# Rebalancing attention heads and gated selection between the Vector engine and GpSimd, with Gs moved into Y and the gate logits moved to another PSUM bank

A Trainium2 kernel in raw Bass, reviewed for correctness before it was run.

## The reference

~~~python
import numpy as np
import jax
import jax.numpy as jnp
def _softmax(x, axis=-1):
    return jax.nn.softmax(x, axis=axis)
def _gelu(x):
    return jax.nn.gelu(x, approximate=True)
def _silu(x):
    return jax.nn.silu(x)
def _sigmoid(x):
    return jax.nn.sigmoid(x)
def _layernorm(x, axis=-1, eps=1e-05):
    m = jnp.mean(x, axis=axis, keepdims=True)
    v = jnp.var(x, axis=axis, keepdims=True)
    return (x - m) / jnp.sqrt(v + eps)
def _scatter_add(tgt, idx, src, axis=0):
    return tgt.at[idx].add(src)
def _segment_sum(src, seg, n):
    return jax.ops.segment_sum(src, seg, n)
kernel_name = 'mk_flamingo_gated_d1_seqx_r4_f3299b'
def setup_inputs(seed: int=0):
    np.random.seed(seed)
    _w = jnp.asarray
    def _rec_inputs():
        import jax
        import jax.numpy as jnp
        _rk = jax.random.key(seed)
        x = -0.0003929 + 0.9999 * jax.random.normal(jax.random.fold_in(_rk, 1), (16, 256, 256), jnp.float32)
        _lenS = 256 - jax.random.randint(jax.random.fold_in(_rk, 7), (16,), 0, max(1, 256 // 4) + 1, jnp.int32)
        _lenS2 = 256 - jax.random.randint(jax.random.fold_in(_rk, 8), (16,), 0, max(1, 256 // 4) + 1, jnp.int32)
        _ctx_1024P = jax.random.normal(jax.random.fold_in(_rk, 11), (16, 16, 256), jnp.float32)
        _ctx_1024c = jax.random.dirichlet(jax.random.fold_in(_rk, 511), 0.3 * jnp.ones((16,), jnp.float32), (16, 256))
        _ctx_1024t = jnp.einsum('bsk,bkd->bsd', _ctx_1024c, _ctx_1024P)
        _ctx_1024t = _ctx_1024t * jax.lax.rsqrt(jnp.mean(jnp.square(_ctx_1024t)) + 1e-12) * 0.953939
        ctx_1024 = 2.81802e-05 + 1.00001 * (_ctx_1024t + 0.3 * jax.random.normal(jax.random.fold_in(_rk, 611), (16, 256, 256), jnp.float32))
        _g = jax.random.normal(jax.random.fold_in(_rk, 9001), (2, 1), jnp.float32)
        _g = jnp.sign(_g) * jnp.maximum(jnp.abs(_g), 1.0) + (_g == 0) * 1.0
        g_xattn = _g[0]
        g_ffn = _g[1]
        return (x, ctx_1024, g_xattn, g_ffn)
    x, ctx_1024, g_xattn, g_ffn = _rec_inputs()
    def _L0_xattn_setup():
        import jax, jax.numpy as jnp
        import numpy as np
        key = jax.random.key(seed)
        ks = jax.random.split(key, 6)
        B, S, D, H = (4, 1024, 256, 16)
        q = jax.random.normal(ks[0], (B, S, D), dtype=jnp.float32)
        encoder_output = jax.random.normal(ks[1], (B, S, D), dtype=jnp.float32)
        W_kv = jax.random.normal(ks[2], (2 * D, D), dtype=jnp.float32) * 0.02
        b_kv = jax.random.normal(ks[3], (2 * D,), dtype=jnp.float32) * 0.02
        W_out = jax.random.normal(ks[4], (D, D), dtype=jnp.float32) * 0.02
        b_out = jax.random.normal(ks[5], (D,), dtype=jnp.float32) * 0.02
        return {'q': q, 'encoder_output': encoder_output, 'W_kv': W_kv, 'b_kv': b_kv, 'W_out': W_out, 'b_out': b_out, 'heads': H}
    _L0_xattn_all = _L0_xattn_setup()
    _L0_xattn_in = {k: v for k, v in _L0_xattn_all.items() if k in ('W_kv', 'b_kv', 'W_out', 'b_out')}
    del _L0_xattn_all
    def _L0_ffn_setup():
        import jax, jax.numpy as jnp
        import numpy as np
        NUM_EXPERTS = 8
        EXPERT_CAPACITY = 2.0
        DIM = 256
        HIDDEN_DIM = 1024
        key = jax.random.key(seed)
        k_x, k_g, k_w1, k_w2 = jax.random.split(key, 4)
        n, t, d, f, e = (8, 256, DIM, HIDDEN_DIM, NUM_EXPERTS)
        x = jax.random.normal(k_x, (n, t, d), dtype=jnp.float32)
        gate_w = jax.random.normal(k_g, (e, d), dtype=jnp.float32) * 0.02
        w1 = jax.random.normal(k_w1, (e, d, f), dtype=jnp.float32) * 0.02
        w2 = jax.random.normal(k_w2, (e, f, d), dtype=jnp.float32) * 0.02
        return {'x': x, 'gate_w': gate_w, 'w1': w1, 'w2': w2}
    _L0_ffn_all = _L0_ffn_setup()
    _L0_ffn_in = {k: v for k, v in _L0_ffn_all.items() if k in ('gate_w', 'w1', 'w2')}
    del _L0_ffn_all
    return {'x': x, 'ctx_1024': ctx_1024, 'g_xattn': g_xattn, 'g_ffn': g_ffn, 'L0_xattn_W_kv': _L0_xattn_in['W_kv'], 'L0_xattn_b_kv': _L0_xattn_in['b_kv'], 'L0_xattn_W_out': _L0_xattn_in['W_out'], 'L0_xattn_b_out': _L0_xattn_in['b_out'], 'L0_ffn_gate_w': _L0_ffn_in['gate_w'], 'L0_ffn_w1': _L0_ffn_in['w1'], 'L0_ffn_w2': _L0_ffn_in['w2']}
def reference(x, ctx_1024, g_xattn, g_ffn, L0_xattn_W_kv, L0_xattn_b_kv, L0_xattn_W_out, L0_xattn_b_out, L0_ffn_gate_w, L0_ffn_w1, L0_ffn_w2):
    import jax
    import jax.numpy as jnp
    def _L0_xattn_ref(q, encoder_output, W_kv, b_kv, W_out, b_out, heads):
        import jax, jax.numpy as jnp
        import numpy as np
        B, S, D = q.shape
        d_k = D // heads
        kv = (encoder_output @ W_kv.T + b_kv).reshape(B, S, heads, d_k, 2)
        k = kv[..., 0]
        v = kv[..., 1]
        qh = q.reshape(B, S, heads, d_k)
        scale = jnp.sqrt(jnp.float32(d_k))
        scores = jnp.einsum('bshd,bstd->bsht', qh, k) / scale
        attn = jax.nn.softmax(scores, axis=-1)
        context = jnp.einsum('bsht,bstd->bshd', attn, v).reshape(B, S, D)
        return context @ W_out.T + b_out
    def _L0_ffn_ref(x, gate_w, w1, w2):
        import jax, jax.numpy as jnp
        import numpy as np
        NUM_EXPERTS = 8
        EXPERT_CAPACITY = 2.0
        DIM = 256
        HIDDEN_DIM = 1024
        n, t, d = x.shape
        e = gate_w.shape[0]
        k = int(EXPERT_CAPACITY * t / e)
        scores = jnp.einsum('ntd,ed->nte', x, gate_w)
        probs = jax.nn.softmax(scores, axis=-1)
        g, m = jax.lax.top_k(probs.transpose(0, 2, 1), k)
        batch_idx = jnp.arange(n)[:, None, None]
        xin = x[batch_idx, m]
        h = jnp.einsum('nekd,edf->nekf', xin, w1)
        h = jax.nn.gelu(h, approximate=False)
        h = jnp.einsum('nekf,efd->nekd', h, w2)
        out_tok = g[..., None] * h
        out = jnp.zeros((n, t, d), dtype=x.dtype).at[batch_idx, m].add(out_tok)
        return out
    x = x + jnp.tanh(g_xattn[0]) * _L0_xattn_ref(_layernorm(x, axis=-1), ctx_1024, L0_xattn_W_kv, L0_xattn_b_kv, L0_xattn_W_out, L0_xattn_b_out, 16)
    x = x + jnp.tanh(g_ffn[0]) * _L0_ffn_ref(_layernorm(x, axis=-1), L0_ffn_gate_w, L0_ffn_w1, L0_ffn_w2)
    return x
_drawn_inputs = setup_inputs
def setup_inputs(seed=0):
    import zlib
    import numpy as np
    out = dict(_drawn_inputs(seed))
    spreads = {}
    factors = {'ctx_1024': 2.744,
     'L0_xattn_W_kv': 2.747,
     'L0_xattn_b_kv': 8.0,
     'L0_xattn_W_out': 2.691,
     'L0_xattn_b_out': 3.543,
     'L0_ffn_gate_w': 3.43,
     'L0_ffn_w1': 3.051,
     'L0_ffn_w2': 2.97}
    for name, (base, spread) in spreads.items():
        noise = np.random.default_rng([zlib.crc32(name.encode()), seed]).standard_normal(out[name].shape)
        drawn = base * np.exp(spread * noise) if base else spread * noise
        out[name] = jnp.asarray(drawn.astype(out[name].dtype))
    for name, factor in factors.items():
        out[name] = (out[name] * factor).astype(out[name].dtype)
    return out
~~~

## The kernel before

This version passed the check below.

Parts that the change does not touch are left out, as marked.

~~~python
from contextlib import ExitStack
import concourse.bass as bass
from concourse import mybir
def flamingo_gated_block_kernel(nc, x, ctx_in, g_xattn, g_ffn, W_kv, b_kv, W_out, b_out, gate_w, w1, w2, out):
    fp32 = mybir.dt.float32
    bf16 = mybir.dt.bfloat16
    f32r = mybir.dt.float32r
    ALU = mybir.AluOpType
    ACT = mybir.ActivationFunctionType
    AX = mybir.AxisListType
    B, T, D = x.shape
    E, _, F = w1.shape
    P = 128
    H = 16
    DK = D // H
    CAP = 2 * T // E
    G = 4
    BG = B // G
    J = T // P
    TG = BG * J
    DC = D // P
    FC = F // P
    EP = E // 2
    HV = 10
    HP = H - HV
    NR = TG + 2
    EPS = 1e-5
    assert 2 * CAP == P and TG == E and BG == 4
    x_t = x.rearrange("b (j p) c -> (b j) p c", p=P)
    c_t = ctx_in.rearrange("b (j p) c -> (b j) p c", p=P)
    o_t = out.rearrange("b (j p) c -> (b j) p c", p=P)
    x2_d = nc.dram_tensor("x2_scratch", [B * J, P, D], fp32).ap()
    Q = 4
    FQ = F // Q
    w1_q = w1.rearrange("e (c p) (q f) -> e q p c f", p=P, q=Q)
    w1x_d = nc.dram_tensor("w1_parts", [E * Q, P, 2, DC, FQ], fp32).ap()
    w2_d = w2.rearrange("e (f p) d -> e p f d", p=P)
    es = ExitStack()
    with es:
        def sb(name, shape, dt=fp32):
            return es.enter_context(nc.sbuf_tensor(name, shape, dt))
        def sb_overlaid(first, second):
            with nc.sbuf_tensor(*first) as one:
                pass
            return one, sb(*second)
        def sem(name):
            return es.enter_context(nc.semaphore(name))
# ... lines 48 to 57 left out
        wkvT = sb("wkvT", [P, DC, 2 * D])
        woT = sb("woT", [P, DC, D])
        gwT = sb("gwT", [P, DC, E])
        bias_b = sb("bias_b", [3, 3 * D], bf16)
        xt = sb("xt", [P, 4, D])
        ct = sb("ct", [P, 2, D])
        ctT = sb("ctT", [P, DC, P])
        q = sb("q", [P, 2, D])
        kvs = sb("kvs", [P, 2, 2 * D])
        prod_v = sb("prod_v", [P, HV * DK * DK])
        prod_p = sb("prod_p", [P, HP * DK * DK])
        wrow = prod_v[:, 0:6 * D].rearrange("p (a c) -> p a c", c=D)
        bias_row = prod_v[0:1, 6 * D:9 * D]
        gwrow = prod_v[0:E, 9 * D:10 * D]
        bias_pc = prod_p[0:1, :].bitcast(bf16)[:, 0:9 * D].rearrange("o (k n) -> o k n", k=3)
        tree_a = sb("tree_a", [P, HP * DK * 8])
        tree_b = sb("tree_b", [P, HP * DK * 4])
        tree_c = sb("tree_c", [P, HP * DK * 2])
        S = sb("S", [P, H * DK])
        Sc = sb("Sc", [P, H * DK])
        mx = sb("mx", [P, H])
        Ex = sb("Ex", [P, H * DK])
        den = sb("den", [P, H])
        rden = sb("rden", [P, H])
# ... lines 82 to 98 left out
        gsum = sb("gsum", [P, J * BG])
        grec = sb("grec", [P, J * BG])
        pr = sb("pr", [P, J, BG, E])
        work, mask, cum = (prod_v[0:BG * E, T * k:T * (k + 1)] for k in range(3))
        top8 = sb("top8", [BG * E, 8])
        spare = sb("spare", [P, 1])
        posm = sb("posm", [P, T])
        posT = sb("posT", [P, J, BG, E])
        Sel, hT = sb_overlaid(("Sel", [P, BG, J, E, CAP], f32r), ("hT", [P, 2, FC, BG * CAP], fp32))
        Gs = sb("Gs", [P, 2, J, E, CAP])
        xin = sb("xin", [P, 2, DC, E, BG, CAP], f32r)
        GT = sb("GT", [P, BG, EP, T])
        w1in, w1s = sb_overlaid(("w1in", [P, Q, 2, DC, FQ], fp32), ("w1s", [P, Q, 2, DC, FQ], f32r))
        w2s = sb("w2s", [P, 2, FC, D])
        ys = sb("ys", [P, 2, 2, D])
        Y = sb("Y", [P, BG, EP, D])
        w1raw = Y
        xr = sb("xr", [P, 4, D])
        bank = [es.enter_context(nc.psum_tensor(f"bank{i}", [P, 512], fp32)) for i in range(8)]
        KV, S0, S1, HB, YB = bank[0:2], bank[2], bank[3], bank[4:6], bank[6:8]
        CB = HB + YB
        setup_loaded, setup_b, gates_tanh = sem("setup_loaded"), sem("setup_b"), sem("gates_tanh")
        ident_ready, consts_ready = sem("ident_ready"), sem("consts_ready")
        setup_t, setup_ev = sem("setup_t"), sem("setup_ev")
        bias_rows, bias_step, bias_moved = sem("bias_rows"), sem("bias_step"), sem("bias_moved")
        mv_set, grec_ready = sem("mv_set"), sem("grec_ready")
        x_loaded, c_loaded = sems("x_loaded", 4), sems("c_loaded", 2)
        ctT_psum, ctT_ready, kv_psum, kvs_ready = sem("ctT_psum"), sem("ctT_ready"), sem("kv_psum"), sem("kvs_ready")
        st_x, st_x2, mv_ready, ve_ready, rs_ready = sem("st_x"), sem("st_x2"), sem("mv_ready"), sem("ve_ready"), sem("rs_ready")
        q_ready, xn_ready = sem("q_ready"), sem("xn_ready")
        xnh_ready, xnl_ready = sem("xnh_ready"), sem("xnl_ready")
        prodv_s, prodp_s, tree_s = sem("prodv_s"), sem("prodp_s"), sem("tree_s")
        Sv_done, Sp_done, mx_done, Sc_ready, E_ready, den_done, rden_done = (
            sem("Sv_done"), sem("Sp_done"), sem("mx_done"), sem("Sc_ready"), sem("E_ready"), sem("den_done"), sem("rden_done"))
        cov_done, cop_done, con_ready = sem("cov_done"), sem("cop_done"), sem("con_ready")
        coT_psum, coT_ready, wo_psum, x2_ready, x2_stored = (
            sem("coT_psum"), sem("coT_ready"), sem("wo_psum"), sem("x2_ready"), sems("x2_stored", 2))
        xnT_psum, xnT_ready, lg_psum, lg_ready = sem("xnT_psum"), sem("xnT_ready"), sem("lg_psum"), sem("lg_ready")
        gstep, gexp_ready, pr_ready, prT_psum, work_ready, found8, removed8, mask_ready, cum_ready, posm_ready = (
            sem("gstep"), sem("gexp_ready"), sem("pr_ready"), sem("prT_psum"), sem("work_ready"), sem("found8"),
            sem("removed8"), sem("mask_ready"), sem("cum_ready"), sem("posm_ready"))
        posT_psum, posT_ready, sel_ready, gs_ready = sem("posT_psum"), sem("posT_ready"), sem("sel_ready"), sem("gs_ready")
        gt_psum, gt_ready, xin_psum, xin_ready = sem("gt_psum"), sem("gt_ready"), sem("xin_psum"), sem("xin_ready")
        w1_loaded, w2_loaded = sems("w1_loaded", Q), sems("w2_loaded", 2)
        raw_loaded, high_made, low_psum, low_made, parts_stored = (
            sems("raw_loaded", Q), sem("high_made"), sem("low_psum"), sem("low_made"), sems("parts_stored", Q))
        minus_ready, w1_ready = sem("minus_ready"), sem("w1_ready")
        h_psum, h_ready, y_psum, y_ready = sem("h_psum"), sem("h_ready"), sem("y_psum"), sem("y_ready")
        y_moved = [sems("y_moved_even", 2), sems("y_moved_odd", 2)]
        comb_psum, fin_ready = sem("comb_psum"), sem("fin_ready")
        xr_loaded, out_stored = sems("xr_loaded", 4), sems("out_stored", 4)
        out_done = sem("out_done")
        block = es.enter_context(nc.Block())
        @block.sync
        def _(sp):
# ... lines 154 to 183 left out
            def move_y(g, e):
                n = g * E + e
                sp.wait_ge(y_ready, 2 * n + 2)
                for beta in range(2):
                    rows = slice(CAP * (e % 2), CAP * (e % 2) + CAP)
                    sp.dma_start(Y[rows, beta:BG:2, e // 2, :], ys[CAP * beta:CAP * beta + CAP, e % 2, :, :]).then_inc(y_moved[e % 2][beta], 16)
            def finish(g):
                for i in range(TG):
# ... lines 192 to 204 left out
            def store_out(g, i):
                t = g * TG + i
                sp.wait_ge(fin_ready, t + 1)
                sp.dma_start(o_t[bass.ds(t, 1)].rearrange("o p c -> p (o c)"), xr[:, i % 4, :]).then_inc(out_stored[i] if i < 4 else out_done, 16)
            sp.dma_start(ct[:, 0, :], c_t[0]).then_inc(c_loaded[0], 16)
            for a in range(DC):
# ... lines 211 to 214 left out
            sp.dma_start(gwrow[:, :], gate_w).then_inc(setup_loaded, 16)
            sp.dma_start(gates[:, 0:1], g_xattn.rearrange("(a n) -> a n", a=1).broadcast_to([P, 1])).then_inc(setup_b, 16)
            sp.dma_start(gates[:, 1:2], g_ffn.rearrange("(a n) -> a n", a=1).broadcast_to([P, 1])).then_inc(setup_b, 16)
            sp.dma_start(con[0:1, 0:D], b_kv.rearrange("(o a n) -> o a n", o=1, a=2)[:, 0, :]).then_inc(setup_b, 16)
            sp.dma_start(co[0:1, 0:D], b_kv.rearrange("(o a n) -> o a n", o=1, a=2)[:, 1, :]).then_inc(setup_b, 16)
            sp.dma_start(bias_row[0:1, 2 * D:3 * D], b_out.rearrange("(o n) -> o n", o=1)).then_inc(setup_b, 16)
            sp.dma_start(xt[:, 0, :], x_t[0]).then_inc(x_loaded[0], 16)
# ... lines 222 to 270 left out
                    if s + 1 < E:
                        load_w2(G - 1, s + 1)
                    move_y(G - 1, s - 1)
            move_y(G - 1, E - 1)
            finish(G - 1)
            for stored in x2_stored:
                sp.wait_ge(stored, 16 * B * J // 2)
        @block.gpsimd
        def _(pool):
            def share(in0, in1, dst, n_tree, done):
                pv = prod_p[:, :].rearrange("p (h a b) -> p h a b", a=DK, b=DK)
                pool.tensor_tensor(pv, in0, in1, ALU.mult).then_inc(prodp_s, 1)
                pool.wait_ge(prodp_s, n_tree + 1)
                src = prod_p[:, :].rearrange("p (r b) -> p r b", b=DK)
                for k, buf in enumerate((tree_a, tree_b, tree_c)):
                    w = DK >> (k + 1)
                    nxt = buf[:, :].rearrange("p (r b) -> p r b", b=w)
                    pool.tensor_tensor(nxt, src[:, :, 0:w], src[:, :, w:2 * w], ALU.add).then_inc(tree_s, 1)
                    pool.wait_ge(tree_s, 3 * n_tree + k + 1)
                    src = nxt
                pool.tensor_tensor(dst.rearrange("p (r b) -> p r b", b=1), src[:, :, 0:1], src[:, :, 1:2], ALU.add).then_inc(done, 1)
            def rsqrt(n):
                pool.wait_ge(ve_ready, n + 1)
                pool.tensor_tensor(rs[:, :], ve[:, :], neg_half[:, :], ALU.pow).then_inc(rs_ready, 1)
            def tile_of(g, i):
                t = g * TG + i
                qi = q[:, i % 2, :].rearrange("p (h d) -> p h d", d=DK)[:, HV:H, :]
                Kv = kvs[:, i % 2, 0:D].rearrange("p (t d) -> p t d", d=DK)
                Vv = kvs[:, i % 2, D:2 * D].rearrange("p (d t) -> p d t", t=DK)
                Ev = Ex[:, :].rearrange("p (h t) -> p h t", t=DK)[:, HV:H, :]
                full = [P, HP, DK, DK]
                pool.wait_ge(q_ready, t + 1)
                pool.wait_ge(kvs_ready, t + 1)
                if not (isinstance(g, int) and g == 0 and i == 0):
                    pool.wait_ge(Sc_ready, t)
                share(Kv.unsqueeze(1).broadcast_to(full), qi.unsqueeze(2).broadcast_to(full),
                      S[:, HV * DK:H * DK], 2 * t, Sp_done)
                rsqrt(NR * g + i + 1)
                pool.wait_ge(E_ready, t + 1)
                if not (isinstance(g, int) and g == 0 and i == 0):
                    pool.wait_ge(con_ready, t)
                share(Vv.unsqueeze(1).broadcast_to(full), Ev.unsqueeze(2).broadcast_to(full),
                      co[:, HV * DK:H * DK], 2 * t + 1, cop_done)
            def attention(g):
                for i in range(TG):
                    tile_of(g, i)
                rsqrt(NR * g + TG + 1)
            def gated_selection(g):
                for b in range(BG):
                    n = g * BG + b
                    pool.wait_ge(sel_ready, n + 1)
                    if b >= 2:
                        pool.wait_ge(gt_psum, J * (n - 1))
                    for j in range(J):
                        ins = pool.tensor_tensor(Gs[:, b % 2, j], Sel[:, b, j].bitcast(fp32), pr[:, j, b, :].unsqueeze(2).broadcast_to([P, E, CAP]), ALU.mult)
                    ins.then_inc(gs_ready, 1)
            pool.iota(iota1[:, :], pattern=[[1, CAP]], base=1, channel_multiplier=0,
                      allow_small_or_imprecise_dtypes=True).then_inc(consts_ready, 1)
            pool.memset(neg_half[:, :], -0.5).then_inc(consts_ready, 1)
            pool.memset(ident[:, :], 0.0).then_inc(ident_ready, 1)
            pool.wait_ge(ident_ready, 1)
            pool.affine_select(out=ident[:, :], in_=ident[:, :], compare_op=ALU.not_equal, fill=1.0,
                               base=0, pattern=[[-1, P]], channel_multiplier=1).then_inc(ident_ready, 1)
            pool.wait_ge(ident_ready, 2)
            pool.tensor_scalar(minus_ident[:, :], ident[:, :], -1.0, None, ALU.mult).then_inc(minus_ready, 1)
            pool.wait_ge(consts_ready, 2)
            rsqrt(0)
            attention(0)
            with pool.Fori(0, G - 1) as g:
                rsqrt(NR * (g + 1))
                gated_selection(g)
                attention(g + 1)
            gated_selection(G - 1)
        @block.vector
        def _(dve):
            def first(g, i=0):
                return isinstance(g, int) and g == 0 and i == 0
            def wait_apart(sem, value):
                dve.wait_ge(sem, value)
                dve.memset(spare[:, :], 0.0)
            def products(in0, in1, dst, n, done):
                pv = prod_v[:, :].rearrange("p (h a b) -> p h a b", a=DK, b=DK)
                dve.tensor_tensor(pv, in0, in1, ALU.mult).then_inc(prodv_s, 1)
                dve.wait_ge(prodv_s, n + 1)
                dve.tensor_reduce(dst, prod_v[:, :].rearrange("p (r b) -> p r b", b=DK), axis=AX.X, op=ALU.add).then_inc(done, 1)
            def stats(g, i_x, i_x2):
                if i_x is not None:
                    t = g * TG + i_x
                    dve.wait_ge(x_loaded[i_x % 4], 16 * (g * (TG // 4) + i_x // 4) + 16)
                    dve.bn_stats(st1[:, :], xt[:, i_x % 4, :]).then_inc(st_x, 1)
                    wait_apart(st_x, t + 1)
                    dve.bn_aggr(mv[:, 0, :], st1[:, :]).then_inc(mv_ready, 1)
                if i_x2 is not None:
                    t = g * TG + i_x2
# ... lines 365 to 368 left out
                done = (TG if i_x is None else i_x + 1) + (0 if i_x2 is None else i_x2 + 1)
                dve.wait_ge(mv_ready, 2 * TG * g + done)
                dve.tensor_scalar(ve[:, :], mv[:, :, 1], EPS, None, ALU.add).then_inc(ve_ready, 1)
            def make_q(g, i):
                dve.tensor_scalar(q[:, i % 2, :], xt[:, i % 4, :], mv[:, 0, 0:1], rs[:, 0:1], ALU.subtract, ALU.mult).then_inc(q_ready, 1)
            def make_xn(g, i):
                if i == 0:
                    dve.wait_ge(xin_psum, 2 * DC * BG * g)
                dve.tensor_scalar(xn[:, i % 2, :], x2[:, i % 2, :], mv[:, 1, 0:1], rs[:, 1:2], ALU.subtract, ALU.mult).then_inc(xn_ready, 1)
            def split_xn(g, i):
                dve.wait_ge(xnh_ready, g * TG + i + 1)
                dve.tensor_tensor(xnl[:, i, :], xn[:, i % 2, :], xnh[:, i, :].bitcast(fp32), ALU.subtract).then_inc(xnl_ready, 1)
            def residual(g, i):
                t = g * TG + i
                dve.wait_ge(wo_psum, t + 1)
                if not (isinstance(g, int) and g == 0 and i < 2):
                    dve.wait_ge(x2_stored[i % 2], 16 * (g * (TG // 2) + i // 2))
                dve.scalar_tensor_tensor(x2[:, i % 2, :], S0[:, 0:D], tanh_g[:, 0:1], xt[:, i % 4, :],
                                         ALU.mult, ALU.add).then_inc(x2_ready, 1)
            def tile_of(g, i):
                t = g * TG + i
                full = [P, HV, DK, DK]
                kvp = KV[i % 2]
                Kp = kvp[:, 0:D].rearrange("p (t d) -> p t d", d=DK)
                Vp = kvp[:, D:2 * D].rearrange("p (d t) -> p d t", t=DK)
                qi = q[:, i % 2, :].rearrange("p (h d) -> p h d", d=DK)[:, 0:HV, :]
                Ev = Ex[:, :].rearrange("p (h t) -> p h t", t=DK)
                dve.wait_ge(kvs_ready, t + 1)
                dve.wait_ge(q_ready, t + 1)
                products(Kp.unsqueeze(1).broadcast_to(full), qi.unsqueeze(2).broadcast_to(full), S[:, 0:HV * DK], 2 * t, Sv_done)
                if i > 0:
                    residual(g, i - 1)
                stats(g, i + 1 if i + 1 < TG else None, i - 1 if i > 0 else None)
                dve.wait_ge(Sp_done, t + 1)
                dve.wait_ge(Sv_done, t + 1)
                Sv = S[:, :].rearrange("p (h t) -> p h t", t=DK)
                dve.reduce_max(mx[:, :], Sv, AX.X).then_inc(mx_done, 1)
                dve.wait_ge(mx_done, t + 1)
                if not first(g, i):
                    dve.wait_ge(E_ready, t)
                dve.tensor_tensor(Sc[:, :].rearrange("p (h t) -> p h t", t=DK), Sv,
                                  mx[:, :].unsqueeze(2).broadcast_to([P, H, DK]), ALU.subtract).then_inc(Sc_ready, 1)
                dve.wait_ge(rs_ready, NR * g + i + 2)
                if i + 1 < TG:
                    if not (isinstance(g, int) and g == 0 and i == 0):
                        dve.wait_ge(cop_done, t)
                    make_q(g, i + 1)
                if i > 0:
                    make_xn(g, i - 1)
                dve.wait_ge(E_ready, t + 1)
                dve.tensor_reduce(den[:, :], Ev, axis=AX.X, op=ALU.add).then_inc(den_done, 1)
                products(Vp.unsqueeze(1).broadcast_to(full), Ev[:, 0:HV, :].unsqueeze(2).broadcast_to(full), co[:, 0:HV * DK], 2 * t + 1, cov_done)
                if i > 0:
                    split_xn(g, i - 1)
                dve.wait_ge(den_done, t + 1)
                dve.reciprocal(rden[:, :], den[:, :]).then_inc(rden_done, 1)
                dve.wait_ge(rden_done, t + 1)
                dve.wait_ge(cop_done, t + 1)
                dve.wait_ge(cov_done, t + 1)
                if not first(g, i):
                    dve.wait_ge(coT_psum, t)
                dve.tensor_tensor(con[:, :].rearrange("p (h d) -> p h d", d=DK), co[:, :].rearrange("p (h d) -> p h d", d=DK),
                                  rden[:, :].unsqueeze(2).broadcast_to([P, H, DK]), ALU.mult).then_inc(con_ready, 1)
            def first_q(g):
                dve.wait_ge(rs_ready, NR * g + 1)
# ... lines 434 to 440 left out
            def gate_softmax(g):
                v8 = lambda m: m[:, :, :, :].rearrange("p j b e -> p (j b) e")
                bc = lambda m: m[:, :].unsqueeze(2).broadcast_to([P, J * BG, E])
                dve.wait_ge(lg_ready, TG * g + TG)
                dve.reduce_max(gmx[:, :], v8(lg), AX.X).then_inc(gstep, 1)
                dve.wait_ge(gstep, 3 * g + 1)
                dve.tensor_tensor(v8(lgs), v8(lg), bc(gmx), ALU.subtract).then_inc(gstep, 1)
                dve.wait_ge(gexp_ready, g + 1)
                dve.reduce_sum(gsum[:, :], v8(pe_), AX.X).then_inc(gstep, 1)
                dve.wait_ge(gstep, 3 * g + 3)
                dve.reciprocal(grec[:, :], gsum[:, :]).then_inc(grec_ready, 1)
                dve.wait_ge(grec_ready, g + 1)
                dve.tensor_tensor(v8(pr), v8(pe_), bc(grec), ALU.mult).then_inc(pr_ready, 1)
            def choose_tokens(g, gl):
                dve.wait_ge(prT_psum, g + 1)
                dve.tensor_copy(work[:, :], S1[0:BG * E, 0:T]).then_inc(work_ready, 1)
                wait_apart(work_ready, g + 1)
                for r in range(CAP // 8):
# ... lines 459 to 466 left out
                dve.wait_ge(mask_ready, g + 1)
                dve.tensor_tensor_scan(cum[:, :], ones_f[0:BG * E, :], mask[:, :], 0.0, ALU.mult, ALU.add).then_inc(cum_ready, 1)
                dve.wait_ge(cum_ready, g + 1)
                dve.tensor_tensor(posm[0:BG * E, :], cum[:, :], mask[:, :], ALU.mult).then_inc(posm_ready, 1)
                if gl is not None:
                    last_sum(gl, TG - 1)
            def last_sum(g, i):
                dve.wait_ge(comb_psum, g * TG + i + 1)
                dve.wait_ge(xr_loaded[i % 4], 16 * (g * (TG // 4) + i // 4) + 16)
                dve.scalar_tensor_tensor(xr[:, i % 4, :], CB[i % 4][:, 0:D], tanh_g[:, 1:2], xr[:, i % 4, :],
                                         ALU.mult, ALU.add).then_inc(fin_ready, 1)
            def selection(g):
                dve.wait_ge(posT_psum, g + 1)
                dve.tensor_copy(posT[:, :, :, :].rearrange("p j b e -> p j (b e)"),
                                S0[:, 0:T].rearrange("p (j n) -> p j n", j=J)[:, :, 0:BG * E]).then_inc(posT_ready, 1)
                dve.wait_ge(posT_ready, g + 1)
                for b in range(BG):
                    for j in range(J):
                        ins = dve.tensor_tensor(Sel[:, b, j], iota1[:, :].unsqueeze(1).broadcast_to([P, E, CAP]),
                                                posT[:, j, b, :].unsqueeze(2).broadcast_to([P, E, CAP]), ALU.is_equal)
                    ins.then_inc(sel_ready, 1)
            dve.memset(ones_f[:, :], 1.0).then_inc(consts_ready, 1)
            dve.memset(ones_b[:, :], 1.0).then_inc(consts_ready, 1)
            dve.memset(posm[:, :], 0.0).then_inc(consts_ready, 1)
            dve.wait_ge(setup_b, 5 * 16)
            for half, row in enumerate((con, co)):
                src = row[0:1, 0:D].rearrange("o (t d two) -> o two t d", d=DK, two=2)
                hk = H // 2
                dve.tensor_copy(bias_row[0:1, D // 2 * half:D // 2 * (half + 1)].rearrange("o (t d) -> o t d", d=DK), src[:, 0])
                dve.tensor_copy(bias_row[0:1, D:2 * D].rearrange("o (d t) -> o t d", t=H)[:, hk * half:hk * (half + 1), :], src[:, 1]).then_inc(bias_rows, 1)
            dve.wait_ge(bias_rows, 2)
            for k in range(3):
# ... lines 499 to 503 left out
            for c in range(DC):
# ... lines 505 to 507 left out
                dve.tensor_copy(wkvT[:, c, D:2 * D].rearrange("p (d t) -> p t d", t=H),
                                src[:, D:2 * D].rearrange("p (t d) -> p t d", d=DK)).then_inc(setup_ev, 1)
                dve.wait_ge(setup_t, 2 * c + 2)
                src = bank[5 + 2 * c]
                dve.tensor_copy(woT[:, c, :], src[:, 0:D])
                dve.tensor_copy(gwT[:, c, :], src[:, D:D + E]).then_inc(setup_ev, 1)
            dve.memset(mv[:, 1, :], 1.0).then_inc(mv_set, 1)
            dve.wait_ge(mv_set, 1)
# ... lines 516 to 536 left out
        def _(act):
            def copy(dst, src, done):
                act.activation(dst, src, ACT.Copy).then_inc(done, 1)
            def take_ctT(g, i):
                act.wait_ge(ctT_psum, g * TG + i + 1)
                copy(ctT[:, :, :].rearrange("p c t -> p (c t)"), S0[:, 0:D], ctT_ready)
            def take_kv(g, i):
                t = g * TG + i
                act.wait_ge(kv_psum, t + 1)
                if not (isinstance(g, int) and g == 0 and i < 2):
                    act.wait_ge(cop_done, t - 1)
                copy(kvs[:, i % 2, :], KV[i % 2][:, :], kvs_ready)
            def exponentials(g, i):
                t = g * TG + i
                act.wait_ge(Sc_ready, t + 1)
                if not (isinstance(g, int) and g == 0 and i == 0):
                    act.wait_ge(cov_done, t)
                    act.wait_ge(cop_done, t)
                act.activation(Ex[:, :], Sc[:, :], ACT.Exp, scale=DK ** -0.5).then_inc(E_ready, 1)
            def take_coT(g, i):
                act.wait_ge(coT_psum, g * TG + i + 1)
                copy(coT[:, :, :].rearrange("p c t -> p (c t)"), S1[:, 0:D], coT_ready)
            def round_xn(g, i):
                act.wait_ge(xn_ready, g * TG + i + 1)
                copy(xnh[:, i, :], xn[:, i % 2, :], xnh_ready)
            def take_xnT(g, i):
                act.wait_ge(xnT_psum, g * TG + i + 1)
                copy(xnT[:, :, :].rearrange("p c t -> p (c t)"), S1[:, 0:D], xnT_ready)
            def take_logits(g, i):
                act.wait_ge(lg_psum, g * TG + i + 1)
                copy(lg[:, i % J, i // J, :], S0[:, 0:E], lg_ready)
            def gelu(g, e, k):
                act.wait_ge(h_psum, Q * (g * E + e) + k + 1)
                if e < 2 and k == 0:
                    act.wait_ge(gs_ready, BG * g + 2 * (e + 1))
                act.activation(hT[:, e % 2, 2 * k:2 * k + 2, :].rearrange("p f n -> p (f n)"), HB[k % 2][:, :], ACT.Gelu).then_inc(h_ready, 1)
            def take_y(g, e, pair):
                n = g * E + e
                act.wait_ge(y_psum, 2 * n + pair + 1)
                if e >= 2:
                    for beta in range(2):
                        act.wait_ge(y_moved[e % 2][beta], 16 * (g * (E // 2) + e // 2))
                copy(ys[:, e % 2, pair, :], YB[pair][:, 0:D], y_ready)
            def take_xin(g, b):
                for m in range(2 * DC):
# ... lines 582 to 600 left out
            def take_GT(g, b):
                for j in range(J):
                    act.wait_ge(gt_psum, J * (g * BG + b) + j + 1)
                    copy(GT[:, b, :, P * j:P * (j + 1)], YB[j][:, :].rearrange("p (e t) -> p e t", e=EP), gt_ready)
            def begin_experts(g):
# ... lines 606 to 685 left out
        def _(pe):
            def transposes(dst, src, n):
                for c in range(n):
                    ins = pe.transpose(dst[:, P * c:P * (c + 1)], src[:, P * c:P * (c + 1)], ident[:, :])
                return ins
            def ctx_transposes(g, i):
                t = g * TG + i
                pe.wait_ge(c_loaded[i % 2], 16 * (g * (TG // 2) + i // 2) + 16)
                if i == 1 and not isinstance(g, int):
                    pe.wait_ge(posT_ready, g)
                elif i >= 3:
                    pe.wait_ge(lg_ready, t - 2)
                transposes(S0, ct[:, i % 2, :], DC).then_inc(ctT_psum, 1)
            def project_kv(g, i):
                t = g * TG + i
                pe.wait_ge(ctT_ready, t + 1)
                if not (isinstance(g, int) and g == 0 and i < 2):
                    pe.wait_ge(cov_done, t - 1)
                for c in range(DC):
                    pe.matmul(KV[i % 2][:, :], ctT[:, c, :], wkvT[:, c, :], start=(c == 0), stop=False)
                pe.matmul(KV[i % 2][:, :], ones_b[:, :], bias_b[:, 0:2 * D], start=False, stop=True).then_inc(kv_psum, 1)
            def co_transposes(g, i):
                t = g * TG + i
                pe.wait_ge(con_ready, t + 1)
                if i == 0 and not isinstance(g, int):
                    pe.wait_ge(work_ready, g)
                transposes(S1, con[:, :], DC).then_inc(coT_psum, 1)
            def project_out(g, i):
                pe.wait_ge(coT_ready, g * TG + i + 1)
                for c in range(DC):
                    pe.matmul(S0[:, 0:D], coT[:, c, :], woT[:, c, :], start=(c == 0), stop=False)
                pe.matmul(S0[:, 0:D], ones_b[:, :], bias_b[:, 2 * D:3 * D], start=False, stop=True).then_inc(wo_psum, 1)
            def xn_transposes(g, i):
                pe.wait_ge(xn_ready, g * TG + i + 1)
                transposes(S1, xn[:, i % 2, :], DC).then_inc(xnT_psum, 1)
            def logits(g, i):
                pe.wait_ge(xnT_ready, g * TG + i + 1)
                for c in range(DC):
                    ins = pe.matmul(S0[:, 0:E], xnT[:, c, :], gwT[:, c, :], start=(c == 0), stop=(c == DC - 1))
                ins.then_inc(lg_psum, 1)
            def hidden(g, e, k):
                n = g * E + e
                pe.wait_ge(w1_ready, Q * n + k + 1)
                if e == 0 and k < 2:
                    pe.wait_ge(xin_ready, 2 * DC * BG * (g + 1))
                else:
                    pe.wait_ge(h_ready, 4 * n + k - 1)
                terms = [(c, w, x_) for c in range(DC) for w, x_ in ((0, 0), (0, 1), (1, 0))]
                for f in range(2):
                    for m, (c, w, x_) in enumerate(terms):
                        ins = pe.matmul(HB[k % 2][:, D * f:D * (f + 1)], w1s[:, k, w, c, P * f:P * (f + 1)],
                                        xin[:, x_, c, e, :, :].rearrange("p b s -> p (b s)"), start=(m == 0), stop=(m == len(terms) - 1))
                ins.then_inc(h_psum, 1)
            def outputs(g, e, pair):
                n = g * E + e
# ... lines 741 to 747 left out
                for f in range(FC):
                    ins = pe.matmul(YB[pair][:, 0:D], hT[:, e % 2, f, P * pair:P * (pair + 1)], w2s[:, e % 2, f, :],
                                    start=(f == 0), stop=(f == FC - 1))
                ins.then_inc(y_psum, 1)
            def gather(g, b):
                n = g * BG + b
                pe.wait_ge(sel_ready, n + 1)
                for m in range(2 * DC):
                    if b > 0 or m >= 2:
                        pe.wait_ge(xin_ready, 2 * DC * n + m - 1)
                    part, c = (xnh, xnl)[m // DC], m % DC
                    for j in range(J):
                        ins = pe.matmul(HB[m % 2][:, :], part[:, J * b + j, P * c:P * (c + 1)],
                                        Sel[:, b, j, :, :].rearrange("p e s -> p (e s)"), start=(j == 0), stop=(j == J - 1))
                    ins.then_inc(xin_psum, 1)
            def gate_transposes(g, b):
                n = g * BG + b
                pe.wait_ge(gs_ready, n + 1)
                for j in range(J):
                    if b > 0:
                        pe.wait_ge(gt_ready, J * (n - 1) + j + 1)
                    transposes(YB[j], Gs[:, b % 2, j, :, :].rearrange("p e s -> p (e s)"), EP).then_inc(gt_psum, 1)
            def begin_experts(g):
                for b in range(BG):
                    gather(g, b)
                    if b > 0:
                        gate_transposes(g, b - 1)
            def combine(g, i):
                b, j = i // J, i % J
                if i == 0:
                    for moved in y_moved[0] + y_moved[1]:
# ... lines 779 to 782 left out
                for ep in range(EP):
                    ins = pe.matmul(CB[i % 4][:, 0:D], GT[:, b, ep, P * j:P * (j + 1)], Y[:, b, ep, :],
                                    start=(ep == 0), stop=(ep == EP - 1))
                ins.then_inc(comb_psum, 1)
            def low_part(e, k):
                pe.wait_ge(high_made, Q * e + k + 1)
# ... lines 789 to 822 left out
            def end_attention(g, gf):
# ... lines 824 to 832 left out
                for j in range(J):
                    ins = pe.transpose(S1[0:BG * E, P * j:P * (j + 1)], pr[:, j, :, :].rearrange("p b e -> p (b e)"), ident[:, :])
                ins.then_inc(prT_psum, 1)
                if gf is not None:
                    for i in range(TG):
                        combine(gf, i)
            def position_transposes(g):
                pe.wait_ge(posm_ready, g + 1)
                for j in range(J):
                    ins = pe.transpose(S0[:, P * j:P * (j + 1)], posm[:, P * j:P * (j + 1)], ident[:, :])
                ins.then_inc(posT_psum, 1)
            pe.wait_ge(ident_ready, 2)
            pe.wait_ge(setup_loaded, 7 * 16)
            for c in range(DC):
                cols = slice(P * c, P * (c + 1))
                for a in range(4):
                    ins = pe.transpose(bank[4 + 2 * c][:, P * a:P * (a + 1)], wrow[:, a, cols], ident[:, :])
                ins.then_inc(setup_t, 1)
                for a in range(2):
                    pe.transpose(bank[5 + 2 * c][:, P * a:P * (a + 1)], wrow[:, 4 + a, cols], ident[:, :])
# ... lines 853 to 874 left out
_INS = ['x', 'ctx_1024', 'g_xattn', 'g_ffn', 'L0_xattn_W_kv', 'L0_xattn_b_kv', 'L0_xattn_W_out', 'L0_xattn_b_out',
        'L0_ffn_gate_w', 'L0_ffn_w1', 'L0_ffn_w2']
_OUTS = [((16, 256, 256), 'float32')]
def kernel(**inputs):
# ... lines 879 to 884 left out
    for name in _INS:
        a = _np.ascontiguousarray(inputs[name])
        arrays[f"in_{name}_dram"] = a
        args.append(nc.dram_tensor(f"in_{name}_dram", a.shape, _mybir.dt.from_np(a.dtype), kind="ExternalInput").ap())
    for i, (shape, dtype) in enumerate(_OUTS):
        dt = _mybir.dt.from_np(_np.dtype(dtype))
        args.append(nc.dram_tensor(f"out_{i}_dram", shape, dt, kind="ExternalOutput").ap())
# ... lines 892 to 896 left out
~~~

## The change

The change splits the per-token attention work unevenly. The Vector engine takes eleven heads of the score products and ten of the context products, and GpSimd takes the rest. The gated selection matrices are shared as well: GpSimd builds two batches of each group, the Vector engine builds the other two, and all four live in the storage of `Y`, which is idle at that time, so the double buffer and its wait go away. The gate logits move from `S0` to unused columns of `S1`, so the context transposes no longer wait for the logits to be copied out.

~~~diff
--- before.py
+++ after.py
@@ -20,10 +20,11 @@
     TG = BG * J
     DC = D // P
     FC = F // P
     EP = E // 2
-    HV = 10
-    HP = H - HV
+    HK, HC = 11, 10
+    HP = H - min(HK, HC)
+    BV = 2
     NR = TG + 2
     EPS = 1e-5
     assert 2 * CAP == P and TG == E and BG == 4
     x_t = x.rearrange("b (j p) c -> (b j) p c", p=P)
@@ -63,9 +64,9 @@
         ct = sb("ct", [P, 2, D])
         ctT = sb("ctT", [P, DC, P])
         q = sb("q", [P, 2, D])
         kvs = sb("kvs", [P, 2, 2 * D])
-        prod_v = sb("prod_v", [P, HV * DK * DK])
+        prod_v = sb("prod_v", [P, max(HK, HC) * DK * DK])
         prod_p = sb("prod_p", [P, HP * DK * DK])
         wrow = prod_v[:, 0:6 * D].rearrange("p (a c) -> p a c", c=D)
         bias_row = prod_v[0:1, 6 * D:9 * D]
         gwrow = prod_v[0:E, 9 * D:10 * D]
@@ -104,15 +105,15 @@
         spare = sb("spare", [P, 1])
         posm = sb("posm", [P, T])
         posT = sb("posT", [P, J, BG, E])
         Sel, hT = sb_overlaid(("Sel", [P, BG, J, E, CAP], f32r), ("hT", [P, 2, FC, BG * CAP], fp32))
-        Gs = sb("Gs", [P, 2, J, E, CAP])
         xin = sb("xin", [P, 2, DC, E, BG, CAP], f32r)
         GT = sb("GT", [P, BG, EP, T])
         w1in, w1s = sb_overlaid(("w1in", [P, Q, 2, DC, FQ], fp32), ("w1s", [P, Q, 2, DC, FQ], f32r))
         w2s = sb("w2s", [P, 2, FC, D])
         ys = sb("ys", [P, 2, 2, D])
         Y = sb("Y", [P, BG, EP, D])
+        Gs = Y[:, :, :, :].rearrange("p b e t -> p b (e t)").rearrange("p b (j e s) -> p b j e s", j=J, e=E)
         w1raw = Y
         xr = sb("xr", [P, 4, D])
         bank = [es.enter_context(nc.psum_tensor(f"bank{i}", [P, 512], fp32)) for i in range(8)]
         KV, S0, S1, HB, YB = bank[0:2], bank[2], bank[3], bank[4:6], bank[6:8]
@@ -136,9 +137,10 @@
         xnT_psum, xnT_ready, lg_psum, lg_ready = sem("xnT_psum"), sem("xnT_ready"), sem("lg_psum"), sem("lg_ready")
         gstep, gexp_ready, pr_ready, prT_psum, work_ready, found8, removed8, mask_ready, cum_ready, posm_ready = (
             sem("gstep"), sem("gexp_ready"), sem("pr_ready"), sem("prT_psum"), sem("work_ready"), sem("found8"),
             sem("removed8"), sem("mask_ready"), sem("cum_ready"), sem("posm_ready"))
-        posT_psum, posT_ready, sel_ready, gs_ready = sem("posT_psum"), sem("posT_ready"), sem("sel_ready"), sem("gs_ready")
+        posT_psum, posT_ready, sel_ready = sem("posT_psum"), sem("posT_ready"), sem("sel_ready")
+        gs_ready, gsv_ready = sem("gs_ready"), sem("gsv_ready")
         gt_psum, gt_ready, xin_psum, xin_ready = sem("gt_psum"), sem("gt_ready"), sem("xin_psum"), sem("xin_ready")
         w1_loaded, w2_loaded = sems("w1_loaded", Q), sems("w2_loaded", 2)
         raw_loaded, high_made, low_psum, low_made, parts_stored = (
             sems("raw_loaded", Q), sem("high_made"), sem("low_psum"), sem("low_made"), sems("parts_stored", Q))
@@ -276,16 +278,18 @@
             for stored in x2_stored:
                 sp.wait_ge(stored, 16 * B * J // 2)
         @block.gpsimd
         def _(pool):
-            def share(in0, in1, dst, n_tree, done):
-                pv = prod_p[:, :].rearrange("p (h a b) -> p h a b", a=DK, b=DK)
+            def share(heads, in0, in1, dst, n_tree, done):
+                full = [P, heads, DK, DK]
+                in0, in1 = in0.unsqueeze(1).broadcast_to(full), in1.unsqueeze(2).broadcast_to(full)
+                pv = prod_p[:, 0:heads * DK * DK].rearrange("p (h a b) -> p h a b", a=DK, b=DK)
                 pool.tensor_tensor(pv, in0, in1, ALU.mult).then_inc(prodp_s, 1)
                 pool.wait_ge(prodp_s, n_tree + 1)
-                src = prod_p[:, :].rearrange("p (r b) -> p r b", b=DK)
+                src = prod_p[:, 0:heads * DK * DK].rearrange("p (r b) -> p r b", b=DK)
                 for k, buf in enumerate((tree_a, tree_b, tree_c)):
                     w = DK >> (k + 1)
-                    nxt = buf[:, :].rearrange("p (r b) -> p r b", b=w)
+                    nxt = buf[:, 0:heads * DK * w].rearrange("p (r b) -> p r b", b=w)
                     pool.tensor_tensor(nxt, src[:, :, 0:w], src[:, :, w:2 * w], ALU.add).then_inc(tree_s, 1)
                     pool.wait_ge(tree_s, 3 * n_tree + k + 1)
                     src = nxt
                 pool.tensor_tensor(dst.rearrange("p (r b) -> p r b", b=1), src[:, :, 0:1], src[:, :, 1:2], ALU.add).then_inc(done, 1)
@@ -293,37 +297,31 @@
                 pool.wait_ge(ve_ready, n + 1)
                 pool.tensor_tensor(rs[:, :], ve[:, :], neg_half[:, :], ALU.pow).then_inc(rs_ready, 1)
             def tile_of(g, i):
                 t = g * TG + i
-                qi = q[:, i % 2, :].rearrange("p (h d) -> p h d", d=DK)[:, HV:H, :]
+                qi = q[:, i % 2, :].rearrange("p (h d) -> p h d", d=DK)[:, HK:H, :]
                 Kv = kvs[:, i % 2, 0:D].rearrange("p (t d) -> p t d", d=DK)
                 Vv = kvs[:, i % 2, D:2 * D].rearrange("p (d t) -> p d t", t=DK)
-                Ev = Ex[:, :].rearrange("p (h t) -> p h t", t=DK)[:, HV:H, :]
-                full = [P, HP, DK, DK]
+                Ev = Ex[:, :].rearrange("p (h t) -> p h t", t=DK)[:, HC:H, :]
                 pool.wait_ge(q_ready, t + 1)
                 pool.wait_ge(kvs_ready, t + 1)
                 if not (isinstance(g, int) and g == 0 and i == 0):
                     pool.wait_ge(Sc_ready, t)
-                share(Kv.unsqueeze(1).broadcast_to(full), qi.unsqueeze(2).broadcast_to(full),
-                      S[:, HV * DK:H * DK], 2 * t, Sp_done)
+                share(H - HK, Kv, qi, S[:, HK * DK:H * DK], 2 * t, Sp_done)
                 rsqrt(NR * g + i + 1)
                 pool.wait_ge(E_ready, t + 1)
                 if not (isinstance(g, int) and g == 0 and i == 0):
                     pool.wait_ge(con_ready, t)
-                share(Vv.unsqueeze(1).broadcast_to(full), Ev.unsqueeze(2).broadcast_to(full),
-                      co[:, HV * DK:H * DK], 2 * t + 1, cop_done)
+                share(H - HC, Vv, Ev, co[:, HC * DK:H * DK], 2 * t + 1, cop_done)
             def attention(g):
                 for i in range(TG):
                     tile_of(g, i)
                 rsqrt(NR * g + TG + 1)
             def gated_selection(g):
-                for b in range(BG):
-                    n = g * BG + b
-                    pool.wait_ge(sel_ready, n + 1)
-                    if b >= 2:
-                        pool.wait_ge(gt_psum, J * (n - 1))
+                for b in range(BG - BV):
+                    pool.wait_ge(sel_ready, g * BG + b + 1)
                     for j in range(J):
-                        ins = pool.tensor_tensor(Gs[:, b % 2, j], Sel[:, b, j].bitcast(fp32), pr[:, j, b, :].unsqueeze(2).broadcast_to([P, E, CAP]), ALU.mult)
+                        ins = pool.tensor_tensor(Gs[:, b, j], Sel[:, b, j].bitcast(fp32), pr[:, j, b, :].unsqueeze(2).broadcast_to([P, E, CAP]), ALU.mult)
                     ins.then_inc(gs_ready, 1)
             pool.iota(iota1[:, :], pattern=[[1, CAP]], base=1, channel_multiplier=0,
                       allow_small_or_imprecise_dtypes=True).then_inc(consts_ready, 1)
             pool.memset(neg_half[:, :], -0.5).then_inc(consts_ready, 1)
@@ -347,13 +345,15 @@
                 return isinstance(g, int) and g == 0 and i == 0
             def wait_apart(sem, value):
                 dve.wait_ge(sem, value)
                 dve.memset(spare[:, :], 0.0)
-            def products(in0, in1, dst, n, done):
-                pv = prod_v[:, :].rearrange("p (h a b) -> p h a b", a=DK, b=DK)
+            def products(heads, in0, in1, dst, n, done):
+                full = [P, heads, DK, DK]
+                in0, in1 = in0.unsqueeze(1).broadcast_to(full), in1.unsqueeze(2).broadcast_to(full)
+                pv = prod_v[:, 0:heads * DK * DK].rearrange("p (h a b) -> p h a b", a=DK, b=DK)
                 dve.tensor_tensor(pv, in0, in1, ALU.mult).then_inc(prodv_s, 1)
                 dve.wait_ge(prodv_s, n + 1)
-                dve.tensor_reduce(dst, prod_v[:, :].rearrange("p (r b) -> p r b", b=DK), axis=AX.X, op=ALU.add).then_inc(done, 1)
+                dve.tensor_reduce(dst, prod_v[:, 0:heads * DK * DK].rearrange("p (r b) -> p r b", b=DK), axis=AX.X, op=ALU.add).then_inc(done, 1)
             def stats(g, i_x, i_x2):
                 if i_x is not None:
                     t = g * TG + i_x
                     dve.wait_ge(x_loaded[i_x % 4], 16 * (g * (TG // 4) + i_x // 4) + 16)
@@ -386,17 +386,16 @@
                 dve.scalar_tensor_tensor(x2[:, i % 2, :], S0[:, 0:D], tanh_g[:, 0:1], xt[:, i % 4, :],
                                          ALU.mult, ALU.add).then_inc(x2_ready, 1)
             def tile_of(g, i):
                 t = g * TG + i
-                full = [P, HV, DK, DK]
                 kvp = KV[i % 2]
                 Kp = kvp[:, 0:D].rearrange("p (t d) -> p t d", d=DK)
                 Vp = kvp[:, D:2 * D].rearrange("p (d t) -> p d t", t=DK)
-                qi = q[:, i % 2, :].rearrange("p (h d) -> p h d", d=DK)[:, 0:HV, :]
+                qi = q[:, i % 2, :].rearrange("p (h d) -> p h d", d=DK)[:, 0:HK, :]
                 Ev = Ex[:, :].rearrange("p (h t) -> p h t", t=DK)
                 dve.wait_ge(kvs_ready, t + 1)
                 dve.wait_ge(q_ready, t + 1)
-                products(Kp.unsqueeze(1).broadcast_to(full), qi.unsqueeze(2).broadcast_to(full), S[:, 0:HV * DK], 2 * t, Sv_done)
+                products(HK, Kp, qi, S[:, 0:HK * DK], 2 * t, Sv_done)
                 if i > 0:
                     residual(g, i - 1)
                 stats(g, i + 1 if i + 1 < TG else None, i - 1 if i > 0 else None)
                 dve.wait_ge(Sp_done, t + 1)
@@ -416,9 +415,9 @@
                 if i > 0:
                     make_xn(g, i - 1)
                 dve.wait_ge(E_ready, t + 1)
                 dve.tensor_reduce(den[:, :], Ev, axis=AX.X, op=ALU.add).then_inc(den_done, 1)
-                products(Vp.unsqueeze(1).broadcast_to(full), Ev[:, 0:HV, :].unsqueeze(2).broadcast_to(full), co[:, 0:HV * DK], 2 * t + 1, cov_done)
+                products(HC, Vp, Ev[:, 0:HC, :], co[:, 0:HC * DK], 2 * t + 1, cov_done)
                 if i > 0:
                     split_xn(g, i - 1)
                 dve.wait_ge(den_done, t + 1)
                 dve.reciprocal(rden[:, :], den[:, :]).then_inc(rden_done, 1)
@@ -484,8 +483,13 @@
                     for j in range(J):
                         ins = dve.tensor_tensor(Sel[:, b, j], iota1[:, :].unsqueeze(1).broadcast_to([P, E, CAP]),
                                                 posT[:, j, b, :].unsqueeze(2).broadcast_to([P, E, CAP]), ALU.is_equal)
                     ins.then_inc(sel_ready, 1)
+                dve.wait_ge(sel_ready, BG * (g + 1))
+                for b in range(BG - BV, BG):
+                    for j in range(J):
+                        ins = dve.tensor_tensor(Gs[:, b, j], Sel[:, b, j].bitcast(fp32), pr[:, j, b, :].unsqueeze(2).broadcast_to([P, E, CAP]), ALU.mult)
+                    ins.then_inc(gsv_ready, 1)
             dve.memset(ones_f[:, :], 1.0).then_inc(consts_ready, 1)
             dve.memset(ones_b[:, :], 1.0).then_inc(consts_ready, 1)
             dve.memset(posm[:, :], 0.0).then_inc(consts_ready, 1)
             dve.wait_ge(setup_b, 5 * 16)
@@ -563,13 +567,14 @@
                 act.wait_ge(xnT_psum, g * TG + i + 1)
                 copy(xnT[:, :, :].rearrange("p c t -> p (c t)"), S1[:, 0:D], xnT_ready)
             def take_logits(g, i):
                 act.wait_ge(lg_psum, g * TG + i + 1)
-                copy(lg[:, i % J, i // J, :], S0[:, 0:E], lg_ready)
+                copy(lg[:, i % J, i // J, :], S1[:, D:D + E], lg_ready)
             def gelu(g, e, k):
                 act.wait_ge(h_psum, Q * (g * E + e) + k + 1)
                 if e < 2 and k == 0:
-                    act.wait_ge(gs_ready, BG * g + 2 * (e + 1))
+                    act.wait_ge(gs_ready, (BG - BV) * (g + 1))
+                    act.wait_ge(gsv_ready, BV * (g + 1))
                 act.activation(hT[:, e % 2, 2 * k:2 * k + 2, :].rearrange("p f n -> p (f n)"), HB[k % 2][:, :], ACT.Gelu).then_inc(h_ready, 1)
             def take_y(g, e, pair):
                 n = g * E + e
                 act.wait_ge(y_psum, 2 * n + pair + 1)
@@ -692,10 +697,8 @@
                 t = g * TG + i
                 pe.wait_ge(c_loaded[i % 2], 16 * (g * (TG // 2) + i // 2) + 16)
                 if i == 1 and not isinstance(g, int):
                     pe.wait_ge(posT_ready, g)
-                elif i >= 3:
-                    pe.wait_ge(lg_ready, t - 2)
                 transposes(S0, ct[:, i % 2, :], DC).then_inc(ctT_psum, 1)
             def project_kv(g, i):
                 t = g * TG + i
                 pe.wait_ge(ctT_ready, t + 1)
@@ -708,8 +711,10 @@
                 t = g * TG + i
                 pe.wait_ge(con_ready, t + 1)
                 if i == 0 and not isinstance(g, int):
                     pe.wait_ge(work_ready, g)
+                if i > 0:
+                    pe.wait_ge(lg_ready, t)
                 transposes(S1, con[:, :], DC).then_inc(coT_psum, 1)
             def project_out(g, i):
                 pe.wait_ge(coT_ready, g * TG + i + 1)
                 for c in range(DC):
@@ -720,9 +725,9 @@
                 transposes(S1, xn[:, i % 2, :], DC).then_inc(xnT_psum, 1)
             def logits(g, i):
                 pe.wait_ge(xnT_ready, g * TG + i + 1)
                 for c in range(DC):
-                    ins = pe.matmul(S0[:, 0:E], xnT[:, c, :], gwT[:, c, :], start=(c == 0), stop=(c == DC - 1))
+                    ins = pe.matmul(S1[:, D:D + E], xnT[:, c, :], gwT[:, c, :], start=(c == 0), stop=(c == DC - 1))
                 ins.then_inc(lg_psum, 1)
             def hidden(g, e, k):
                 n = g * E + e
                 pe.wait_ge(w1_ready, Q * n + k + 1)
@@ -761,13 +766,16 @@
                                         Sel[:, b, j, :, :].rearrange("p e s -> p (e s)"), start=(j == 0), stop=(j == J - 1))
                     ins.then_inc(xin_psum, 1)
             def gate_transposes(g, b):
                 n = g * BG + b
-                pe.wait_ge(gs_ready, n + 1)
+                if b < BG - BV:
+                    pe.wait_ge(gs_ready, (BG - BV) * g + b + 1)
+                else:
+                    pe.wait_ge(gsv_ready, BV * g + b - (BG - BV) + 1)
                 for j in range(J):
                     if b > 0:
                         pe.wait_ge(gt_ready, J * (n - 1) + j + 1)
-                    transposes(YB[j], Gs[:, b % 2, j, :, :].rearrange("p e s -> p (e s)"), EP).then_inc(gt_psum, 1)
+                    transposes(YB[j], Gs[:, b, j, :, :].rearrange("p e s -> p (e s)"), EP).then_inc(gt_psum, 1)
             def begin_experts(g):
                 for b in range(BG):
                     gather(g, b)
                     if b > 0:
~~~

## The check

The check is the build for the chip, then a run in the instruction-level simulator with its race detector on. The run must end, and the outputs must be finite and agree with the reference within bounds. The ways it can end:

A. it passes
B. a data race: two accesses to the same memory (SBUF, PSUM or DRAM) that nothing orders, a PSUM bank conflict among them
C. a semaphore race: a wait that different increments can meet, or an increment or clear that is not ordered with a wait and can change what the wait sees
D. deadlock or hang: instructions wait on each other for ever, whether the build finds the cycle, the simulator stops, or the run times out
E. NaN or inf turns up in an output or on the way
F. wrong values: finite, but they differ from the reference by more than the check allows
G. a read of memory that was never written or still holds another tile's data, or an access out of bounds
H. the build refuses the kernel: no space, an operand or instruction that the hardware rules do not allow, or a check of the builder such as low-precision accumulation
I. the chip stops the program with an error

## The review, before the run

**`Gs` over `Y` (most at stake).** `Y` holds 4·4·256 = 4096 floats per partition, and `Gs` is 4·2·8·64 = 4096. The rearrange is contiguous and fp32 on both sides. `Y` has three other users.

- Combine of the previous group reads `Y` on the PE. `choose_tokens` ends in `last_sum(gl, TG - 1)`, which waits for `comb_psum` of the last tile before `selection(g)` starts, so the Vector writes come after. GpSimd follows through `sel_ready`. Combine itself waits on every `y_moved`, so the old DMAs into `Y` have landed.
- `move_y(g, e)` overwrites `Gs` of the same group. It waits `y_ready, 2 * n + 2`, which follows `outputs` on the PE. `gate_transposes` writes `YB` and waits on `gs_ready` or `gsv_ready` and, for b > 0, on earlier `gt_ready`, never on `y_ready`. The last one, whose call is not shown, must therefore precede `outputs(g, 0, ·)`, which uses the same banks. All `Gs` reads are then finished.
- `w1raw = Y` is used while the weights are split. The split's low-part results must have left PSUM before `gather(0, 0)` takes `HB` with only a `sel_ready` wait. That places the split before the logits/`posT_psum` chain that `selection(0)` depends on. Its call sites are not shown, so this is inferred.

**`Sel` and `hT` overlay.** Half 0 of `hT` covers batches 0 and 1, and half 1 covers batches 2 and 3. `gelu` now waits for both `gs_ready` 2(g+1) and `gsv_ready` 2(g+1) before either half. The PE gathers are implied by `h_psum`.

**Counts.** GpSimd adds 2 to `gs_ready` per group. The PE waits 2g+1 and 2g+2 for b = 0, 1. The Vector engine adds 2 to `gsv_ready`, and the waits for b = 2, 3 are 2g+1 and 2g+2. Each semaphore has one incrementing engine. With four slots, dropping the `gt_psum` wait is sound.

**Vector read-after-write.** `dve.wait_ge(sel_ready, BG * (g + 1))` covers `Sel`. `pr` was already consumed by the PE before `prT_psum`, which the Vector engine has waited on. The next write of `pr` follows GpSimd's later `cop_done`.

**Logits in `S1[:, D:D+E]`.**
- `logits` waits `xnT_ready`, so ScalarE has left the bank.
- The next `S1` writer is `co_transposes(g, i)`, which now waits `lg_ready, t`, meaning tiles up to i−1 are copied.
- For i = 0 the `work_ready` wait covers it, since `work` derives from all logits. The `prT` transposes follow the softmax of those logits.
- The start flag clears bits for the whole bank, as the Trainium skill's PSUM page says, but no other accumulation group is open in `S1`.

**Could the new `lg_ready` wait deadlock?** It needs `logits(i-1)` ahead of `co_transposes(i)` on the PE.
- The old code implies that order. For the last tile, `xnT` in `S1` was protected from `co_transposes` only by the wait inside `logits`.
- Placing `logits(i-1)` after `project_out(i)` would have overwritten `S0` before `residual(i)` read it.
- ScalarE must likewise take logits i−1 before `coT` i, because for the last tile `project_out(i)` overwrote the old logits with only `coT_ready` as guard.

**Dropped wait in `ctx_transposes`.** For i ≥ 3 the previous `S0` data is `project_out(i-3)`. `xn_transposes(i-3)` has already waited on `xn_ready`, which follows that residual on the Vector engine. `project_kv(i-1)` has waited for `ctT_ready`.

**Head split.** DVE writes S columns 0:176 and GpSimd 176:256 (5 heads); for co it is 0:160 and 160:256 (6 heads). `prod_v` is 11·256 and `prod_p` 6·256. The tree slices scale with `heads`. The aliases `wrow`, `bias_row`, `gwrow` and `bias_pc` still fit.

**Space and numerics.** Removing `Gs` frees 8 KiB per partition, and `prod_v` grows by 1 KiB. One head's score sum changes rounding order in fp32, leaving a small chance of a flipped top-k choice.

**Least trust:** the reuse of `Y` by `Gs` around the hidden split of `w1` and the hidden last `gate_transposes`.

Chances: A 88%, B 5%, C 1%, D 2%, E 0.5%, F 2%, G 0.5%, H 1%, I 0%.

Forecast: A

## The result

The version passed the check.

## An earlier try

An earlier version of this change failed with a data race:

~~~text
PsumBankConflict: PSUM bank conflict (core 0): PE WRITE(bank3) and the earlier Activation READ(bank3) both use PSUM bank 3, partitions 0-31, and nothing orders them: the earlier instruction is Activation instruction #29 and engine PE is only synchronized with Activation instructions through #28. Two engines may not access one 2048-byte PSUM bank within the same 32-partition quadrant at the same time, reads included and whether or not their bytes overlap (here partitions 0-127 on Activation and 0-127 on PE): the bank is one single-ported RAM per partition and the hardware does not arbitrate. On trn2 the NEFF runs to completion and NRT reports TRAINIUM_NC_ERROR_TYPE_PSUM_COLLISION (NRT_EXEC_COMPLETED_WITH_ERR, code 1004), a colliding read can return corrupted data and a colliding Activation or DVE write is mostly dropped; measured for every pairing of a PE write, an Activation read or write and a DVE read or write in one block, clean across quadrants and across banks. Order the two with a semaphore wait, or put them on different banks. (neuron-cc's scheduler fences such pairs, in a pass concourse does not run; Tile serializes the accesses to each PSUM bank.)
[cut]
~~~

From that version to this one:

~~~diff
--- before.py
+++ after.py
@@ -706,31 +706,31 @@
                     pe.wait_ge(cov_done, t - 1)
                 for c in range(DC):
                     pe.matmul(KV[i % 2][:, :], ctT[:, c, :], wkvT[:, c, :], start=(c == 0), stop=False)
                 pe.matmul(KV[i % 2][:, :], ones_b[:, :], bias_b[:, 0:2 * D], start=False, stop=True).then_inc(kv_psum, 1)
             def co_transposes(g, i):
                 t = g * TG + i
                 pe.wait_ge(con_ready, t + 1)
                 if i == 0 and not isinstance(g, int):
                     pe.wait_ge(work_ready, g)
+                if i > 0:
+                    pe.wait_ge(lg_ready, t)
                 transposes(S1, con[:, :], DC).then_inc(coT_psum, 1)
             def project_out(g, i):
                 pe.wait_ge(coT_ready, g * TG + i + 1)
                 for c in range(DC):
                     pe.matmul(S0[:, 0:D], coT[:, c, :], woT[:, c, :], start=(c == 0), stop=False)
                 pe.matmul(S0[:, 0:D], ones_b[:, :], bias_b[:, 2 * D:3 * D], start=False, stop=True).then_inc(wo_psum, 1)
             def xn_transposes(g, i):
                 pe.wait_ge(xn_ready, g * TG + i + 1)
                 transposes(S1, xn[:, i % 2, :], DC).then_inc(xnT_psum, 1)
             def logits(g, i):
                 pe.wait_ge(xnT_ready, g * TG + i + 1)
-                if not (isinstance(g, int) and g == 0 and i == 0):
-                    pe.wait_ge(lg_ready, g * TG + i)
                 for c in range(DC):
                     ins = pe.matmul(S1[:, D:D + E], xnT[:, c, :], gwT[:, c, :], start=(c == 0), stop=(c == DC - 1))
                 ins.then_inc(lg_psum, 1)
             def hidden(g, e, k):
                 n = g * E + e
                 pe.wait_ge(w1_ready, Q * n + k + 1)
                 if e == 0 and k < 2:
                     pe.wait_ge(xin_ready, 2 * DC * BG * (g + 1))
                 else:
~~~

## Which parts matter

Each of these was run through the same check:

- the change without its part at lines 712 to 769 (from `transposes(S1, con[:, :], DC).then_inc(coT_psum, 1)`) of the kernel before: read memory that it had not written, or went out of bounds ("RuntimeError: Attempt to read data for psum tensor bank3 (id: 4) accessed memory that's uninitialized")

## Why

**The logits' new bank decides this case, and an earlier try shows the slip.** `S1` is `bank[3]`, the bank named in the earlier try's conflict. The clash was a PE write against an earlier Activation read there. That version already wrote the logits to `S1[:, D:D + E]`, but its only new guard was a `lg_ready` wait inside `logits`.

Before the change the logits lay in `S0`. The later writers there included `ctx_transposes`, which for i ≥ 3 waited on `lg_ready, t - 2`, and `project_out(i)`, which waits on `coT_ready`. In `S1` the next writer after `logits(g, i - 1)` is `co_transposes(g, i)`, which comes before `project_out(i)` and otherwise waits on `con_ready`. That wait comes from the Vector engine and did not cover the copy in `take_logits`. A wait inside `logits(g, i)` comes after that write, so it is too late.

The final version places `pe.wait_ge(lg_ready, t)` directly before `transposes(S1, con[:, :], DC)`. The value t means that tiles up to i−1 of this group are copied. The tool message does not name the PE write. The diff between the two versions, which moves only this wait, points to `co_transposes`.

The bytes do not matter here. The logits use columns 256 to 263 and the transposes use columns 0 to 255, yet the two engines share the bank and its quadrants. The PSUM page of the Trainium skill says the same: guard PSUM by bank and quadrant, not by address.

**The new wait does not hang.** It needs `logits(g, i - 1)` earlier in PE order than `co_transposes(g, i)`. The loop that sets this order is left out above, but the run ended. Dropping the wait in `logits` is sound, because `logits(g, i)` follows `co_transposes(g, i)` through `coT_ready`, `wo_psum` and `xn_ready`. For i = 0 in later groups, `work_ready` follows the softmax of all earlier logits.

**Writer and reader of the logits moved together.** With the part at lines 712 to 769 left out, `logits` still wrote `S0[:, 0:E]` while `take_logits` read `S1[:, D:D + E]`. That run stopped on uninitialised memory in bank3. It shows that the two addresses must agree. It does not test the wait by itself.

**`Gs` inside `Y`.** Both hold 4096 floats per partition.
- Earlier combine reads end before the Vector engine leaves `last_sum`, which waits on `comb_psum`, and `selection` comes after that. GpSimd follows through `sel_ready`.
- Later writes by `move_y` wait on `y_ready`, which follows `outputs` on the PE.

The calls that fix the last `gate_transposes` and the `w1raw` phase are left out above. For them the clean race detector is the evidence.

**Counts.** Each group adds 2 to `gs_ready` and 2 to `gsv_ready`, and the waits in `gate_transposes` and `gelu` use those strides. Keeping the old `n + 1` on `gs_ready` would ask for up to 16 of a semaphore that ends at 8, so the PE would wait for ever. The run with lines 712 to 769 left out kept that wait but stopped on the bank3 read, so no run shows the hang.

**The Vector engine's own read of `Sel`.** `dve.wait_ge(sel_ready, BG * (g + 1))` orders it. The VectorE page of the Trainium skill says that the drain between Vector instructions does not make such a read safe. Leaving the wait out was not run.

**Heads.** `S` splits at column 176 and `co` at 160, the same on both engines, and each product buffer is sized for the larger share.

**Not settled.** No run isolates the `Y` reuse, the `ctx_transposes` wait that was dropped, or the head split. The final pass alone covers them.

## On a chip

The simulator run is clean of bank conflicts, but nothing shown is a run of this version on a chip. The ScalarE page of the Trainium skill gives measured `exp` errors of up to 165 ULP, and nothing shown says whether the simulator reproduces them, so a near-tie in the top-k choice could fall the other way on silicon.

## The review in hindsight

The forecast was right. The step that decided it was asking who writes `S1` after the logits: "The next `S1` writer is `co_transposes(g, i)`, which now waits `lg_ready, t`". The earlier try failed for want of exactly that wait. The review also checked that the wait could not deadlock, by deriving the PE order from what the old passing code already required, and the run agrees.

There are two small flaws. "For i ≥ 3 the previous `S0` data is `project_out(i-3)`" is stated as a fact, although the PE order that fixes it is in lines left out above. It should have been marked as inferred, as the `Y` points were. The review also never said outright that `take_logits` and `logits` both moved to the same columns, the mismatch on which the run with a part left out stopped.

## What to carry to other kernels

When a PSUM result moves to another bank, list every engine's accesses to the new bank in program order, reads included. Check that the result's write is ordered after those before it, and that the next access by any engine other than the reader's waits for the result's reader. A wait at the next write of the same columns can be too late, because engines collide by bank and quadrant, even on disjoint columns. Move the producer's and the consumer's address together, or the consumer reads bytes that the producer did not write, here PSUM that nothing had written.
